# A change to a kernel

A Trainium2 kernel in raw Bass for eight cores. Each change is traced through the code before it is run; then its result is given, and at the end why.

## The inputs

From the reference program:

~~~python
kernel_name = 'mk_prb_d1_jaxref_1024_84a341'
def setup_inputs(seed: int = 0):
    np.random.seed(seed)
    _w = jnp.asarray
    def _L0_attn_setup():
        import jax, jax.numpy as jnp
        import numpy as np
        SCALE = 1024 ** (-0.5)
        key = jax.random.key(seed)
        ks = jax.random.split(key, 5)
        b, s, d = (4, 4096, 1024)
        x = jax.random.normal(ks[0], (b, s, d), dtype=jnp.float32)
        w_std = (2.0 / (d + d)) ** 0.5
        Wq = jax.random.normal(ks[1], (d, d), dtype=jnp.float32) * w_std
        Wk = jax.random.normal(ks[2], (d, d), dtype=jnp.float32) * w_std
        Wv = jax.random.normal(ks[3], (d, d), dtype=jnp.float32) * w_std
        Wr = jax.random.normal(ks[4], (d, d), dtype=jnp.float32) * w_std
        return {'x': x, 'Wq': Wq, 'Wk': Wk, 'Wv': Wv, 'Wr': Wr}
    _L0_attn_in = _L0_attn_setup()
    def _L0_ffn_setup():
        import jax, jax.numpy as jnp
        import numpy as np
        HIDDEN = 1024
        INNER = 4096
        def _weight_quant(w):
            scale = 1.0 / jnp.clip(jnp.mean(jnp.abs(w)), 1e-05)
            wq = jnp.clip(jnp.round(w * scale), -1.0, 1.0) / scale
            return w + jax.lax.stop_gradient(wq - w)
        def _act_quant(x):
            scale = 127.0 / jnp.clip(jnp.max(jnp.abs(x), axis=-1, keepdims=True), 1e-05)
            xq = jnp.clip(jnp.round(x * scale), -128.0, 127.0) / scale
            return x + jax.lax.stop_gradient(xq - x)
        def _bitlinear(x, w):
            return jnp.einsum('bsi,oi->bso', _act_quant(x), _weight_quant(w))
        key = jax.random.key(seed)
        k0, k1, k2, k3 = jax.random.split(key, 4)
        x = jax.random.normal(k0, (4, 2048, HIDDEN), dtype=jnp.float32)
        w_gate = jax.random.normal(k1, (INNER, HIDDEN), dtype=jnp.float32) / np.sqrt(HIDDEN)
        w_up = jax.random.normal(k2, (INNER, HIDDEN), dtype=jnp.float32) / np.sqrt(HIDDEN)
        w_down = jax.random.normal(k3, (HIDDEN, INNER), dtype=jnp.float32) / np.sqrt(INNER)
        return {'x': x, 'w_gate': w_gate, 'w_up': w_up, 'w_down': w_down}
    _L0_ffn_in = _L0_ffn_setup()
    _d = {
        "L0_attn_x": _L0_attn_in["x"],
        "L0_attn_Wq": _L0_attn_in["Wq"],
        "L0_attn_Wk": _L0_attn_in["Wk"],
        "L0_attn_Wv": _L0_attn_in["Wv"],
        "L0_attn_Wr": _L0_attn_in["Wr"],
        "L0_ffn_w_gate": _L0_ffn_in["w_gate"],
        "L0_ffn_w_up": _L0_ffn_in["w_up"],
        "L0_ffn_w_down": _L0_ffn_in["w_down"],
    }
    _x0 = _d["L0_attn_x"]
    _d["L0_attn_x"] = jax.random.normal(jax.random.fold_in(jax.random.key(seed), 1), (16, 2048, 1024), dtype=_x0.dtype)
    del _x0
    return _d
~~~

## The kernel

This version passes the check below. Parts that the changes do not touch are left out, as marked.

~~~python
import numpy as np
import concourse.bass as bass
import concourse.mybir as mybir
from concourse.bass_utils import run_bass_kernel_spmd
from contextlib import ExitStack
F32 = mybir.dt.float32
BF16 = mybir.dt.bfloat16
FP8 = mybir.dt.float8e4
AF = mybir.ActivationFunctionType
ALU = mybir.AluOpType
AX = mybir.AxisListType
B = 2
S = 2048
D = 1024
I = 4096
TP = 128
NTB = S // TP
NT = B * NTB
SCALE = float(D) ** -0.5
EPS = 1e-5
# ... lines 21 to 27 stand in the diff
bn mv ln rstd xn16 tn xnT xnT_st
q q_max q_exp q_rec q_w2 q_sum gq
k p_max p_exp p_rec p_w2 k_sum gk_row gk_mm gk_col
cv_wq cv_wk cv_wv cv_wr wabs ws_red ws_mm ws_mean ws_inv
t_round t_low tern
wp0 wp1 wc0 wc1 wc_st0 wc_st1 wc_ld
xq_ld0 xq_ld1 xc xm xinv xs cgu xr xi tx xiT
gu g h hm hx hinv hs hr hq hq_st
hq_ld0 hq_ld1 th hqT xt_ld0 xt_ld1 xr_ld0 xr_ld1 c z cd d y y_st0 y_st1""".split()
def build_nc():
    nc = bass.Bass("TRN2", target_bir_lowering=False, dynamic_dma_scratch_size=2048)
    x_h = nc.dram_tensor("x", [NT * TP, D], F32, kind="ExternalInput").ap()
    wq_h = nc.dram_tensor("wq", [D, D], F32, kind="ExternalInput").ap()
    wk_h = nc.dram_tensor("wk", [D, D], F32, kind="ExternalInput").ap()
    wvT_h = nc.dram_tensor("wvT", [D, D], F32, kind="ExternalInput").ap()
    wr_h = nc.dram_tensor("wr", [D, D], F32, kind="ExternalInput").ap()
    wgT_h = nc.dram_tensor("wgT", [D, I], F32, kind="ExternalInput").ap()
    wuT_h = nc.dram_tensor("wuT", [D, I], F32, kind="ExternalInput").ap()
    wdT_h = nc.dram_tensor("wdT", [I, D], F32, kind="ExternalInput").ap()
    y_h = nc.dram_tensor("y", [NT * TP, D], F32, kind="ExternalOutput").ap()
    xnT_h = nc.dram_tensor("xnT_s", [NT * TP, D], BF16, kind="Internal").ap()
    hq_h = nc.dram_tensor("hq_s", [NT * TP, I], BF16, kind="Internal").ap()
    wc1_h = nc.dram_tensor("wc1_s", [128, 8 * D], BF16, kind="Internal").ap()
    def sb(name, shape, dtype, off_kb):
        return nc.alloc_sbuf_tensor_at(name, shape, dtype, offset=int(off_kb * KB)).ap()
# ... lines 53 to 62 left out
    wmean = sb("wmean", [128, 4], F32, 4.21875)
    winv = sb("winv", [128, 4], F32, 4.25)
    gkcol = sb("gkcol", [128, 16], F32, 4.28125)
    bnst = cut(sb("bnst", [128, 24], F32, 4.34375), 2, 12)
    hm4 = sb("hm4", [128, 4], F32, 4.4375)
    mv = sb("mv", [128, 2 * NT], F32, 4.46875)
    cgu = sb("cgu", [128, 2 * NT], F32, 4.71875)
    def column(name, i):
        return sb(name, [128, NT], F32, 4.96875 + 0.125 * i)
    lnv, rstd, qneg, qsum, qrec = [column(n, i) for i, n in enumerate(
        ("lnv", "rstd", "qneg", "qsum", "qrec"))]
    pneg, psum_, prec, xmax, xinv, xsc = [column(n, 5 + i) for i, n in enumerate(
        ("pneg", "psum_", "prec", "xmax", "xinv", "xsc"))]
    hmax, hinv, hsc, cdv = [column(n, 11 + i) for i, n in enumerate(
        ("hmax", "hinv", "hsc", "cdv"))]
    wg8 = sb("wg8", [128, 8 * I], FP8, 8.25)
    wu8 = sb("wu8", [128, 8 * I], FP8, 40.25)
    wq_sb = sb("wq_sb", [128, 8 * D], BF16, 40.25)
# ... lines 81 to 87 stand in the diff
    h_sb = sb("h_sb", [128, I], F32, 120.25)
    wk_sb = [sb("wk0_sb", [128, 8 * D], BF16, 136.25), sb("wk1_sb", [128, 8 * D], BF16, 40.25)]
    wc_sb = sb("wc_sb", [128, 8 * D], BF16, 136.25)
    wring = cut(sb("wring", [128, NW * D], F32, 152.25), NW, D)
    xring = cut(sb("xring", [128, 4 * D], F32, 176.25), 4, D)
    tlow = cut(sb("tlow", [128, 2 * D], BF16, 192.25), 2, D)
    junk = sb("junk", [128, D], BF16, 196.25)
    gqbc = cut(sb("gqbc", [128, 2 * D], F32, 198.25), 2, D)
    e_sb = cut(sb("e_sb", [128, 2 * D], F32, 206.25), 2, D)
    w2 = cut(sb("w2", [128, 2 * D], BF16, 214.25), 2, D)
    xc = sb("xc", [128, D], F32, 198.25)
    g_sb = cut(sb("g_sb", [128, 2 * 512], F32, 202.25), 2, 512)
# ... lines 100 to 103 left out
    hqT_b = sb("hqT_b", [128, I], BF16, 8.25)
    P01 = nc.alloc_psum_tensor("P01", [128, D], F32).ap()
    P23 = nc.alloc_psum_tensor("P23", [128, D], F32).ap()
    P45 = nc.alloc_psum_tensor("P45", [128, D], F32).ap()
# ... lines 108 to 110 left out
    pair = [P01, P23]
# ... lines 112 to 114 left out
    def half(ap, i):
        return ap[:, i * 512:(i + 1) * 512]
    def blk(ap, k):
        return ap[:, k * 128:(k + 1) * 128]
    def col(ap, t):
        return ap[:, t:t + 1]
    def on_slot(n, t):
        return 16 * (t // n + 1)
    def hqT_home(q):
        return hqT_b if q >= NT - LAG and (q - (NT - LAG)) % 2 == 0 else hqT_a
    def piece_order():
        out = [("wq", k) for k in range(8)]
        for t in range(NT):
            out.append(("absg", t))
            if 18 <= t < 26:
                out.append(("wk", t - 18))
        for t in range(NT):
            out.append(("absu", t))
            if 3 <= t < 11:
# ... lines 134 to 149 stand in the diff
    POS = {p: i for i, p in enumerate(PIECES)}
# ... lines 151 to 157 stand in the diff
            return wvT_h[k * 128:(k + 1) * 128, :]
        if kind == "wr":
            return wr_h[(k % 8) * 128:(k % 8 + 1) * 128, :]
# ... lines 161 to 171 stand in the diff
    def piece_at(p):
        i = POS[p]
        return wring[i % NW], "w_ld%d" % (i % NW), 16 * (i // NW + 1)
    with ExitStack() as stack:
        M = {n: stack.enter_context(nc.semaphore(n)) for n in EVENTS}
        block = stack.enter_context(nc.Block())
        def sync_prog(e):
            pos = [0]
            def pieces_through(p):
                while pos[0] <= POS[p]:
                    i = pos[0]
                    if i >= NW:
                        name, value = piece_freed(PIECES[i - NW])
                        e.wait_ge(M[name], value)
                    e.dma_start(out=wring[i % NW], in_=piece_src(PIECES[i])).then_inc(
                        M["w_ld%d" % (i % NW)], 16)
                    pos[0] += 1
# ... lines 189 to 195 left out
            def down_loads(q):
# ... lines 197 to 199 left out
                else:
                    e.wait_ge(M["k_sum"], NT)
                    e.wait_ge(M["wc_st%d" % s], 4 * 16)
                    e.wait_ge(M["xnT_st"], 16 * NT)
                e.dma_start(out=xt[s], in_=xnT_h[rows(q), :]).then_inc(M["xt_ld%d" % s], 16)
                if q >= 2:
                    e.wait_ge(M["y_st%d" % s], on_slot(2, q - 2))
                e.dma_start(out=xring[2 + s], in_=x_h[rows(q), :]).then_inc(M["xr_ld%d" % s], 16)
                e.wait_ge(M["hq_st"], 16 * (q + 1))
                for r in range(4):
                    if 4 * q + r >= 2:
                        e.wait_ge(M["th"], 4 * q + r - 1)
                    e.dma_start(out=hqr[r % 2], in_=hq_h[rows(q), r * D:(r + 1) * D]).then_inc(
                        M["hq_ld%d" % (r % 2)], 16)
# ... lines 214 to 230 stand in the diff
            e.wait_ge(M["y_st1"], 16 * NTB)
        def gpsimd_prog(e):
            e.iota(iotat[:], [[1, 128]], channel_multiplier=-1,
                   allow_small_or_imprecise_dtypes=True).then_inc(M["iota"], 1)
        def vector_prog(e):
            e.memset(ones_b[:], 1.0).then_inc(M["consts"], 1)
            e.memset(ones_f[:], 1.0).then_inc(M["consts"], 1)
            e.memset(epsv[:], EPS).then_inc(M["consts"], 1)
            e.memset(magv[:], MAGIC).then_inc(M["consts"], 1)
            e.wait_ge(M["iota"], 1)
            e.tensor_single_scalar(ident[:], iotat[:], 0.0, ALU.is_equal).then_inc(M["consts"], 1)
            def moments(t):
                xb = xring[t % 4]
                e.wait_ge(M["x_ld%d" % (t % 4)], on_slot(4, t))
                for i in range(2):
                    e.bn_stats(bnst[t % 2][:, 6 * i:6 * i + 6], half(xb, i)).then_inc(M["bn"], 1)
                e.wait_ge(M["bn"], 2 * t + 2)
                e.bn_aggr(mv[:, 2 * t:2 * t + 2], bnst[t % 2]).then_inc(M["mv"], 1)
            def normalise(t):
                e.wait_ge(M["rstd"], t + 1)
                if t >= 2:
                    e.wait_ge(M["tn"], t - 1)
                e.tensor_scalar(xn16[t % 2], xring[t % 4], col(mv, 2 * t), col(rstd, t),
                                ALU.subtract, ALU.mult).then_inc(M["xn16"], 1)
            def to_bf16(p, home, event, scale):
                slot, sem, value = piece_at(p)
                e.wait_ge(M[sem], value)
                e.tensor_scalar_mul(home, slot, scale).then_inc(M[event], 1)
            def query_max(t):
                e.wait_ge(M["q"], t + 1)
                e.reduce_max(col(qneg, t), pair[t % 2][:], axis=AX.X,
                             negate=True).then_inc(M["q_max"], 1)
            def query_weighted(t):
                e.wait_ge(M["q_exp"], t + 1)
                e.reciprocal(col(qrec, t), col(qsum, t)).then_inc(M["q_rec"], 1)
# ... lines 266 to 268 left out
                e.scalar_tensor_tensor(w2[t % 2], pair[t % 2][:], col(qrec, t), e_sb[t % 2],
                                       ALU.mult, ALU.mult).then_inc(M["q_w2"], 1)
            def key_weight(n):
                b, k = divmod(n, 8)
                slot, sem, value = piece_at(("wk", n))
                e.wait_ge(M[sem], value)
                e.wait_ge(M["gq"], b + 1)
                e.tensor_tensor(wk_sb[b][:, k * D:(k + 1) * D], slot, gqbc[b],
                                ALU.mult).then_inc(M["cv_wk"], 1)
            def key_max(t):
                e.wait_ge(M["k"], t + 1)
                e.reduce_max(col(pneg, t), pair[t % 2][:], axis=AX.X,
                             negate=True).then_inc(M["p_max"], 1)
            def key_weighted(t):
                e.wait_ge(M["p_exp"], t + 1)
                e.reciprocal(col(prec, t), col(psum_, t)).then_inc(M["p_rec"], 1)
                e.wait_ge(M["p_rec"], t + 1)
                if t >= 2:
                    e.wait_ge(M["k_sum"], t - 1)
                else:
                    e.wait_ge(M["q_sum"], NT)
                e.scalar_tensor_tensor(w2[t % 2], pair[t % 2][:], col(prec, t), e_sb[t % 2],
                                       ALU.mult, ALU.mult).then_inc(M["p_w2"], 1)
            def weight_sum(i):
                e.wait_ge(M["wabs"], 32 * (i + 1))
                e.reduce_sum(col(wred, i), wsum[:, 32 * i:32 * i + 32],
                             axis=AX.X).then_inc(M["ws_red"], 1)
            def weight_mean(i):
                e.wait_ge(M["ws_mm"], i + 1)
                e.tensor_scalar(col(wmean, i), P7f[:, 0:1], 1.0 / (I * D), 1e-5, ALU.mult,
                                ALU.max).then_inc(M["ws_mean"], 1)
                e.wait_ge(M["ws_mean"], i + 1)
                e.reciprocal(col(winv, i), col(wmean, i)).then_inc(M["ws_inv"], 1)
            def ternary(kind, k):
                n = {"rndg": 0, "rndu": 32, "rndd": 64}[kind] + k
                slot, _, _ = piece_at((kind, k))
                e.wait_ge(M["t_round"], n + 1)
                if n >= 2:
                    e.wait_ge(M["tern"], n - 1)
                e.tensor_scalar(tlow[n % 2], slot, MAGIC, 1.0, ALU.subtract,
                                ALU.min).then_inc(M["t_low"], 1)
                if kind == "rndd":
# ... lines 311 to 317 stand in the diff
                                    saturate=False).then_inc(M["tern"], 1)
            def key_total(b):
                e.wait_ge(M["gk_mm"], b + 1)
                e.tensor_scalar_mul(gkcol[:, 8 * b:8 * b + 8], P6f[:, 0:8],
# ... lines 322 to 342 stand in the diff
            weight_sum(0)
            for t in range(NT):
# ... lines 345 to 373 stand in the diff
                                ALU.subtract, ALU.mult).then_inc(M["xc"], 1)
                e.wait_ge(M["xc"], t + 1)
                e.reduce_max(col(xmax, t), xc[:], axis=AX.X,
                             apply_absolute_value=True).then_inc(M["xm"], 1)
                e.wait_ge(M["xm"], t + 1)
                e.tensor_scalar(col(xinv, t), col(xmax, t), 1e-5, 1.0 / 127.0, ALU.max,
# ... lines 380 to 387 stand in the diff
                e.wait_ge(M["xr"], t + 1)
# ... lines 389 to 412 stand in the diff
                e.scalar_tensor_tensor(h_sb[:, jj * 512:(jj + 1) * 512], half(P23, jj % 2),
                                       col(cgu, 2 * t + 1), g_sb[n % 2], ALU.mult,
                                       ALU.mult).then_inc(M["h"], 1)
                if jj % 2 == 1:
                    r = jj // 2
                    e.wait_ge(M["h"], n + 1)
                    e.reduce_max(hm4[:, r:r + 1], h_sb[:, r * D:(r + 1) * D], axis=AX.X,
                                 apply_absolute_value=True).then_inc(M["hm"], 1)
            def quantise_h(t):
                e.wait_ge(M["hm"], 4 * t + 4)
                e.reduce_max(col(hmax, t), hm4[:], axis=AX.X).then_inc(M["hx"], 1)
                e.wait_ge(M["hx"], t + 1)
                e.tensor_scalar(col(hinv, t), col(hmax, t), 1e-5, 1.0 / 127.0, ALU.max,
                                ALU.mult).then_inc(M["hinv"], 1)
                e.wait_ge(M["hinv"], t + 1)
                e.reciprocal(col(hsc, t), col(hinv, t)).then_inc(M["hs"], 1)
# ... lines 429 to 431 left out
                for r in range(4):
                    hr = h_sb[:, r * D:(r + 1) * D]
                    e.tensor_scalar(hr, hr, col(hsc, t), MAGIC, ALU.mult,
                                    ALU.add).then_inc(M["hr"], 1)
                    e.wait_ge(M["hr"], 4 * t + r + 1)
                    e.tensor_scalar_sub(hq[:, r * D:(r + 1) * D], hr, MAGIC).then_inc(M["hq"], 1)
            def add_rows(q, i):
                if i == 0:
                    e.wait_ge(M["xr_ld%d" % (q % 2)], on_slot(2, q))
                    e.tensor_scalar_mul(col(cdv, q), col(hinv, q), wmean[:, 2:3]).then_inc(M["cd"], 1)
                e.wait_ge(M["c"], 2 * q + i + 1)
                xr = half(xring[2 + q % 2], i)
                e.tensor_tensor(xr, xr, half(P45, i), ALU.add).then_inc(M["z"], 1)
            def add_down(q):
                e.wait_ge(M["cd"], q + 1)
                for i in range(2):
                    e.wait_ge(M["d"], 2 * q + i + 1)
                    e.wait_ge(M["z"], 2 * q + i + 1)
# ... lines 450 to 474 stand in the diff
            for q in range(NT - LAG, NT):
                add_rows(q, 0)
                add_rows(q, 1)
                add_down(q)
        def scalar_prog(e):
            e.preload_act_table_set("natural_log_exp_and_others")
            def x_load(t):
                if t >= 4:
                    e.wait_ge(M["xn16"], t - 3)
                e.dma_start(out=xring[t % 4], in_=x_h[rows(t), :]).then_inc(
                    M["x_ld%d" % (t % 4)], 16)
            def inv_std(t):
                e.wait_ge(M["mv"], t + 1)
                e.activation(col(lnv, t), col(mv, 2 * t + 1), AF.Ln,
                             bias=epsv[:, 0:1]).then_inc(M["ln"], 1)
                e.wait_ge(M["ln"], t + 1)
                e.activation(col(rstd, t), col(lnv, t), AF.Exp, scale=-0.5).then_inc(M["rstd"], 1)
            def rows_out(t):
                e.wait_ge(M["tn"], t + 1)
                e.copy(xnT[t], tbank[t % 2][:]).then_inc(M["xnT"], 1)
            def rows_store(t):
                e.wait_ge(M["xnT"], t + 1)
                e.dma_start(out=xnT_h[rows(t), :], in_=xnT[t]).then_inc(M["xnT_st"], 16)
            def query_exp(t):
# ... lines 499 to 501 left out
                e.activation(e_sb[t % 2], pair[t % 2][:], AF.Exp, bias=col(qneg, t),
                             accum_out=col(qsum, t)).then_inc(M["q_exp"], 1)
            def key_exp(t):
                e.wait_ge(M["p_max"], t + 1)
                if t >= 2:
                    e.wait_ge(M["p_w2"], t - 1)
                e.activation(e_sb[t % 2], pair[t % 2][:], AF.Exp, bias=col(pneg, t),
                             accum_out=col(psum_, t)).then_inc(M["p_exp"], 1)
            def query_total(b):
                e.wait_ge(M["q_sum"], NTB * (b + 1))
                e.copy(gqbc[b], P45[:]).then_inc(M["gq"], 1)
            def key_row(b):
                e.wait_ge(M["k_sum"], NTB * (b + 1))
                e.copy(gqbc[b][0:1, :], P45[0:1, :]).then_inc(M["gk_row"], 1)
            def sum_abs(n):
                slot, sem, value = piece_at((("absg", "absu", "absd")[n // 32], n % 32))
                e.wait_ge(M[sem], value)
                if n:
                    e.wait_ge(M["wabs"], n)
                e.activation(junk[:], slot, AF.Abs, accum_out=col(wsum, n)).then_inc(M["wabs"], 1)
            def round_piece(n):
                i = n // 32
                slot, sem, value = piece_at((("rndg", "rndu", "rndd")[i], n % 32))
                e.wait_ge(M["ws_inv"], i + 1)
# ... lines 526 to 549 stand in the diff
                    query_total(1)
                if t == 17:
                    key_row(0)
                key_exp(t)
                sum_abs(32 + t)
# ... lines 555 to 568 stand in the diff
                    e.wait_ge(M["gu"], 8 * (t - 1))
                e.copy(xiT[t % 2], P7[:]).then_inc(M["xiT"], 1)
            def silu(t, jj):
                n = 8 * t + jj
                e.wait_ge(M["gu"], n + 1)
                if n >= 2:
                    e.wait_ge(M["h"], n - 1)
                e.activation(g_sb[n % 2], half(P01, jj % 2), AF.Silu,
                             scale=col(cgu, 2 * t)).then_inc(M["g"], 1)
            def hqT_out(q, r):
                e.wait_ge(M["th"], 4 * q + r + 1)
                if q:
                    e.wait_ge(M["d"], 2 * q if q < NT - LAG else 2 * (q - 1))
                e.copy(hqT_home(q)[:, r * D:(r + 1) * D], P6[:]).then_inc(M["hqT"], 1)
            def hq_store(t):
                e.wait_ge(M["hq"], 4 * t + 4)
                e.dma_start(out=hq_h[rows(t), :], in_=hq[:]).then_inc(M["hq_st"], 16)
            def y_store(q):
                e.wait_ge(M["y"], 2 * q + 2)
                e.dma_start(out=y_h[rows(q), :], in_=xring[2 + q % 2]).then_inc(
                    M["y_st%d" % (q % 2)], 16)
# ... lines 590 to 599 stand in the diff
                    if jj == 1 and t:
                        hq_store(t - 1)
                    if jj == 2 and q >= 1:
# ... lines 603 to 617 stand in the diff
                    hqT_out(q, r)
                y_store(q - 1)
            y_store(NT - 1)
        def tensor_prog(e):
            e.wait_ge(M["consts"], NCONST)
            def turned(bank, of, event):
                for k in range(8):
                    inst = e.transpose(blk(bank, k), blk(of, k), ident[:])
                inst.then_inc(M[event], 1)
            def turn_rows(t):
                e.wait_ge(M["xn16"], t + 1)
                if t >= 2:
                    e.wait_ge(M["xnT"], t - 1)
# ... lines 631 to 636 stand in the diff
                                        start=(k == 0), stop=(k == 7))
                inst.then_inc(M[event], 1)
            def query(t):
                e.wait_ge(M["xnT"], t + 1)
                if t >= 2:
                    e.wait_ge(M["q_w2"], t - 1)
                project(t, wq_sb, "q")
            def key(t):
                e.wait_ge(M["p_w2"] if t >= 2 else M["q_w2"], t - 1 if t >= 2 else NT - 1 + t)
                if t % NTB == 0:
                    e.wait_ge(M["cv_wk"], 8 * (t // NTB + 1))
                project(t, wk_sb[t // NTB], "k")
            def total(t, event):
                for i in range(2):
                    inst = e.matmul(half(P45, i), ones_b[:], half(w2[t % 2], i),
                                    start=(t % NTB == 0), stop=(t % NTB == NTB - 1))
                inst.then_inc(M[event], 1)
# ... lines 654 to 658 left out
            def key_sum(t):
                e.wait_ge(M["p_w2"], t + 1)
                if t == 0:
                    e.wait_ge(M["gq"], 2)
                if t == NTB:
                    e.wait_ge(M["gk_row"], 1)
                total(t, "k_sum")
            def weight_total(i):
                e.wait_ge(M["ws_red"], i + 1)
                e.matmul(P7f[:, 0:1], ones_f[:], col(wred, i), start=True,
                         stop=True).then_inc(M["ws_mm"], 1)
            def key_column(b):
                e.wait_ge(M["gk_row"], b + 1)
                for k in range(8):
                    inst = e.matmul(P6f[:, k:k + 1], blk(gqbc[b], k)[0:1, :], ones_f[0:1, 0:1],
# ... lines 674 to 684 stand in the diff
                key(t)
                if t == 0:
                    query_sum(NT - 1)
                else:
                    key_sum(t - 1)
                if t == 1:
                    weight_total(0)
                if t == 18:
                    key_column(0)
# ... lines 694 to 725 stand in the diff
                for k in range(8):
                    c = k * I + jj * 512
                    e.matmul(half(P01, jj % 2), blk(xiT[t % 2], k), wg8[:, c:c + 512],
                             start=(k == 0), stop=(k == 7))
                    inst = e.matmul(half(P23, jj % 2), blk(xiT[t % 2], k), wu8[:, c:c + 512],
                                    start=(k == 0), stop=(k == 7))
                inst.then_inc(M["gu"], 1)
            def turn_hidden(q, r):
                e.wait_ge(M["hq_ld%d" % (r % 2)], 16 * (2 * q + r // 2 + 1))
                if 4 * q + r:
                    e.wait_ge(M["hqT"], 4 * q + r)
                turned(P6, hqr[r % 2], "th")
            def rows_times_joint(q, i):
# ... lines 739 to 744 left out
                for k in range(8):
                    c = k * D + i * 512
                    inst = e.matmul(half(P45, i), blk(xt[q % 2], k), wc_sb[:, c:c + 512],
                                    start=(k == 0), stop=(k == 7))
                inst.then_inc(M["c"], 1)
            def down(q, turn_next):
                e.wait_ge(M["hqT"], 4 * q + 4)
                home = hqT_home(q)
                for i in range(2):
                    e.wait_ge(M["z"], 2 * q + i + 1)
                    for k in range(32):
                        c = k * D + i * 512
                        inst = e.matmul(half(P45, i), blk(home, k), wd8[:, c:c + 512],
                                        start=(k == 0), stop=(k == 31))
                        if k == 31:
                            inst.then_inc(M["d"], 1)
# ... lines 761 to 773 stand in the diff
                    if jj == 4 and t + 1 < NT:
                        turn_xi(t + 1)
                    if q >= 0 and jj in (5, 6):
                        rows_times_joint(q, jj - 5)
                if q == 0:
                    e.wait_ge(M["tern"], 96)
                if q >= 0:
                    down(q, t == NT - 1)
            for q in range(NT - LAG, NT):
                rows_times_joint(q, 0)
                rows_times_joint(q, 1)
                down(q, q + 1 < NT)
# ... lines 786 to 792 left out
def kernel(L0_attn_x, L0_attn_Wq, L0_attn_Wk, L0_attn_Wv, L0_attn_Wr,
           L0_ffn_w_gate, L0_ffn_w_up, L0_ffn_w_down):
    x = np.ascontiguousarray(np.asarray(L0_attn_x, dtype=np.float32))
    wq = np.ascontiguousarray(np.asarray(L0_attn_Wq, dtype=np.float32))
    wk = np.ascontiguousarray(np.asarray(L0_attn_Wk, dtype=np.float32))
    wvT = np.ascontiguousarray(np.asarray(L0_attn_Wv, dtype=np.float32).T)
    wr = np.ascontiguousarray(np.asarray(L0_attn_Wr, dtype=np.float32))
# ... lines 800 to 802 left out
    if not _NC_CACHE:
        _NC_CACHE.append(build_nc())
    nc = _NC_CACHE[0]
    in_maps = []
    for c in range(8):
        in_maps.append({
            "x": np.ascontiguousarray(x[2 * c:2 * c + 2].reshape(NT * TP, D)),
            "wq": wq, "wk": wk, "wvT": wvT, "wr": wr,
# ... lines 811 to 815 left out
~~~

## The check

Each version is built for the chip and then run in the instruction-level simulator with its race detector on. The run must end, and the outputs must be finite and agree with the reference within bounds. A version can fail by a data race, a semaphore race, a deadlock, NaN or inf, wrong values, a read of memory that it has not written, or a refusal by the build. The simulator fills memory that was never written with NaN and refuses most reads of bytes that still belong to an earlier tile.

## Change 1, to the kernel above

~~~diff
--- before.py
+++ after.py
@@ -21,7 +21,7 @@
 KB = 1024
 MAGIC = 1.5 * 2.0 ** 23
 NW = 6
-LAG = 5
+LAG = 9
 NCONST = 5
 EVENTS = """iota consts
 x_ld0 x_ld1 x_ld2 x_ld3 w_ld0 w_ld1 w_ld2 w_ld3 w_ld4 w_ld5
@@ -81,7 +81,7 @@
     xn16 = cut(sb("xn16", [128, 2 * D], BF16, 56.25), 2, D)
     xnT = cut(sb("xnT", [128, NT * D], BF16, 72.25), NT, D)
     wvT_sb = sb("wvT_sb", [128, 8 * D], BF16, 72.25)
-    wr_sb = [sb("wr0_sb", [128, 8 * D], BF16, 88.25), sb("wr1_sb", [128, 8 * D], BF16, 104.25)]
+    wr_sb = sb("wr_sb", [128, 8 * D], BF16, 88.25)
     wd8 = sb("wd8", [128, 32 * D], FP8, 72.25)
     hqT_a = sb("hqT_a", [128, I], BF16, 104.25)
     hq = sb("hq", [128, I], BF16, 112.25)
@@ -134,16 +134,15 @@
                 out.append(("wk", t + 5))
             if t >= 2:
                 out.append(("rndg", t - 2))
-            if 17 <= t < 25:
-                out.append(("wv", t - 17))
-            if 24 <= t:
-                out.append(("wr", t - 24))
-        out += [("rndg", 30), ("rndg", 31)] + [("rndu", k) for k in range(8)]
-        out += [("wr", 8 + k) for k in range(8)]
-        for m in range(8):
-            out.append(("wq2", m))
-            out += [("rndu", 8 + 3 * m + i) for i in range(3)]
-        out += [("absd", k) for k in range(32)]
+        out += [("rndg", 30), ("rndg", 31)] + [("rndu", k) for k in range(32)]
+        for jj in range(8):
+            out += [("wv", jj), ("wr", jj), ("absd", jj)]
+        for b in range(2):
+            for jj in range(8):
+                out += [("wq2", 8 * b + jj), ("absd", 8 + 16 * b + jj)]
+            if b == 0:
+                for jj in range(8):
+                    out += [("wr", 8 + jj), ("absd", 16 + jj)]
         out += [("rndd", k) for k in range(32)]
         return out
     PIECES = piece_order()
@@ -151,7 +150,7 @@
     def piece_src(p):
         kind, k = p
         if kind in ("wq", "wq2"):
-            return wq_h[k * 128:(k + 1) * 128, :]
+            return wq_h[(k % 8) * 128:(k % 8 + 1) * 128, :]
         if kind == "wk":
             return wk_h[(k % 8) * 128:(k % 8 + 1) * 128, :]
         if kind == "wv":
@@ -161,11 +160,11 @@
         if kind in ("absd", "rndd"):
             return wdT_h[k * 128:(k + 1) * 128, :]
         w = wgT_h if kind in ("absg", "rndg") else wuT_h
-        return w[(k // 4) * 128:(k // 4 + 1) * 128, (k % 4) * D:(k % 4 + 1) * D]
+        return w[(k % 8) * 128:(k % 8 + 1) * 128, (k // 8) * D:(k // 8 + 1) * D]
     def piece_freed(p):
         kind, k = p
         return {"wq": ("cv_wq", k + 1), "wk": ("cv_wk", k + 1), "wv": ("cv_wv", k + 1),
-                "wr": ("cv_wr", k + 1), "wq2": ("wc1", 2 * k + 2),
+                "wr": ("cv_wr", k + 1), "wq2": ("wc%d" % (k // 8), 2 * (k % 8) + 2),
                 "absg": ("wabs", k + 1), "absu": ("wabs", 32 + k + 1), "absd": ("wabs", 64 + k + 1),
                 "rndg": ("t_low", k + 1), "rndu": ("t_low", 32 + k + 1),
                 "rndd": ("t_low", 64 + k + 1)}[kind]
@@ -214,17 +213,17 @@
                 if q == NTB - 1:
                     e.wait_ge(M["c"], 2 * NTB)
                     e.dma_start(out=wc_sb[:], in_=wc1_h[:, :]).then_inc(M["wc_ld"], 16)
-            pieces_through(("wr", 15))
+            pieces_through(("absu", 8))
             x_again(0)
             x_again(1)
             pieces_through(("rndu", 31))
             for t in range(NT + LAG):
                 if t + 2 < NT:
                     x_again(t + 2)
-                if t < 2:
-                    pieces_through(("absd", 16 * t + 15))
-                elif t < 5:
-                    pieces_through(("rndd", min(31, 11 * (t - 2) + 10)))
+                if 1 <= t < 5:
+                    pieces_through(("absd", 8 * t - 1))
+                elif 5 <= t < 9:
+                    pieces_through(("rndd", 8 * (t - 5) + 7))
                 if t >= LAG:
                     down_loads(t - LAG)
             e.wait_ge(M["y_st0"], 16 * NTB)
@@ -311,7 +310,7 @@
                     home = wd8[:, k * D:(k + 1) * D]
                 else:
                     w8 = wg8 if kind == "rndg" else wu8
-                    c = (k // 4) * I + (k % 4) * D
+                    c = (k % 8) * I + (k // 8) * D
                     home = w8[:, c:c + D]
                 e.wait_ge(M["t_low"], n + 1)
                 e.tensor_scalar_max(home, tlow[n % 2], -1.0,
@@ -322,21 +321,25 @@
                                     1.0 / SCALE).then_inc(M["gk_col"], 1)
                 e.wait_ge(M["gk_col"], b + 1)
             def value_out(n):
-                b, k = divmod(n, 8)
-                to_bf16(("wr", n), wr_sb[b][:, k * D:(k + 1) * D], "cv_wr", col(gkcol, n))
+                k = n % 8
+                to_bf16(("wr", n), wr_sb[:, k * D:(k + 1) * D], "cv_wr", col(gkcol, n))
             moments(0)
             normalise(0)
             moments(1)
+            for k in range(4):
+                to_bf16(("wq", k), wq_sb[:, k * D:(k + 1) * D], "cv_wq", SCALE)
             normalise(1)
-            for k in range(8):
+            moments(2)
+            for k in range(4, 8):
                 to_bf16(("wq", k), wq_sb[:, k * D:(k + 1) * D], "cv_wq", SCALE)
-            moments(2)
+            normalise(2)
+            moments(3)
             for t in range(NT):
                 query_max(t)
                 if t + 3 < NT:
-                    moments(t + 3)
-                if t + 2 < NT:
-                    normalise(t + 2)
+                    normalise(t + 3)
+                if t + 4 < NT:
+                    moments(t + 4)
                 query_weighted(t)
                 if 18 <= t < 26:
                     key_weight(t - 18)
@@ -345,29 +348,13 @@
                 key_max(t)
                 if t == 1:
                     weight_mean(0)
+                if t >= 3:
+                    ternary("rndg", t - 3)
+                key_weighted(t)
                 if 3 <= t < 11:
                     key_weight(t + 5)
-                if t >= 3:
-                    ternary("rndg", t - 3)
                 if t == 19:
                     key_total(0)
-                if t == 17:
-                    e.wait_ge(M["xnT_st"], 16 * NT)
-                if 17 <= t < 25:
-                    k = t - 17
-                    to_bf16(("wv", k), wvT_sb[:, k * D:(k + 1) * D], "cv_wv", 1.0)
-                if 24 <= t:
-                    value_out(t - 24)
-                key_weighted(t)
-            weight_sum(1)
-            for k in (29, 30, 31):
-                ternary("rndg", k)
-            weight_mean(1)
-            for k in range(8):
-                ternary("rndu", k)
-            key_total(1)
-            for n in range(8, 16):
-                value_out(n)
             def quantise_x(t):
                 e.wait_ge(M["xq_ld%d" % (t % 2)], on_slot(2, t))
                 e.tensor_scalar(xc[:], xring[t % 2], col(mv, 2 * t), col(rstd, t),
@@ -380,8 +367,6 @@
                                 ALU.mult).then_inc(M["xinv"], 1)
                 e.wait_ge(M["xinv"], t + 1)
                 e.reciprocal(col(xsc, t), col(xinv, t)).then_inc(M["xs"], 1)
-                e.tensor_scalar_mul(cgu[:, 2 * t:2 * t + 2], wmean[:, 0:2],
-                                    col(xinv, t)).then_inc(M["cgu"], 1)
                 e.wait_ge(M["xs"], t + 1)
                 e.tensor_scalar(xc[:], xc[:], col(xsc, t), MAGIC, ALU.mult,
                                 ALU.add).then_inc(M["xr"], 1)
@@ -389,24 +374,28 @@
                 if t:
                     e.wait_ge(M["tx"], t)
                 e.tensor_scalar_sub(xi[:], xc[:], MAGIC).then_inc(M["xi"], 1)
-            for m in range(8):
-                slot, sem, value = piece_at(("wq2", m))
+            def row_scales(t):
+                e.tensor_scalar_mul(cgu[:, 2 * t:2 * t + 2], wmean[:, 0:2],
+                                    col(xinv, t)).then_inc(M["cgu"], 1)
+            def joint_out(b, m):
+                slot, sem, value = piece_at(("wq2", 8 * b + m))
                 e.wait_ge(M[sem], value)
-                e.wait_ge(M["wp0"], m + 1)
-                for i in range(2):
-                    c = m * D + i * 512
-                    e.tensor_tensor(wc_sb[:, c:c + 512], half(slot, i), half(P01, i),
-                                    ALU.add).then_inc(M["wc0"], 1)
-                e.wait_ge(M["wp1"], m + 1)
-                if m >= 2:
+                if b == 1 and m >= 2:
                     e.wait_ge(M["wc_st%d" % (m % 2)], on_slot(2, m - 2))
                 for i in range(2):
-                    e.tensor_tensor(half(w2[m % 2], i), half(slot, i), half(P23, i),
-                                    ALU.add).then_inc(M["wc1"], 1)
-                for i in range(3):
-                    ternary("rndu", 8 + 3 * m + i)
-                if m == 5:
-                    quantise_x(0)
+                    home = wc_sb[:, m * D:(m + 1) * D] if b == 0 else w2[m % 2]
+                    e.wait_ge(M["wp%d" % b], 2 * m + i + 1)
+                    e.tensor_tensor(half(home, i), half(slot, i), half(P45, i),
+                                    ALU.add).then_inc(M["wc%d" % b], 1)
+            weight_sum(1)
+            quantise_x(0)
+            weight_mean(1)
+            row_scales(0)
+            for k in (29, 30, 31):
+                ternary("rndg", k)
+            key_total(1)
+            for k in range(8):
+                ternary("rndu", k)
             def hidden(t, jj):
                 n = 8 * t + jj
                 e.wait_ge(M["g"], n + 1)
@@ -450,25 +439,29 @@
                     xr = half(xring[2 + q % 2], i)
                     e.scalar_tensor_tensor(xr, half(P45, i), col(cdv, q), xr, ALU.mult,
                                            ALU.add).then_inc(M["y"], 1)
-            rnd = [0]
             for t in range(NT):
                 q = t - LAG
-                if t == 2:
-                    weight_sum(2)
                 for jj in range(8):
+                    step = 8 * t + jj
                     hidden(t, jj)
-                    if jj == 1:
-                        if t == 2:
-                            weight_mean(2)
-                        if t + 1 < NT:
-                            quantise_x(t + 1)
+                    if jj == 1 and t + 1 < NT:
+                        quantise_x(t + 1)
+                        row_scales(t + 1)
+                    if t == 0 and jj % 2 == 0 and jj < 6:
+                        for k in range(8):
+                            ternary("rndu", 8 + 4 * jj + k)
+                    if t in (1, 3):
+                        value_out(4 * (t - 1) + jj)
+                    if t in (2, 4):
+                        joint_out(t // 2 - 1, jj)
+                    if step == 39:
+                        weight_sum(2)
+                    if step == 40:
+                        weight_mean(2)
+                    if 42 <= step < 74:
+                        ternary("rndd", step - 42)
                     if q >= 0 and jj in (5, 6):
                         add_rows(q, jj - 5)
-                    if 2 <= t < 5 and jj >= 2:
-                        for _ in range(2):
-                            if rnd[0] < min(32, 11 * (t - 1)):
-                                ternary("rndd", rnd[0])
-                                rnd[0] += 1
                 quantise_h(t)
                 if q >= 0:
                     add_down(q)
@@ -526,24 +519,37 @@
                 e.wait_ge(M[sem], value)
                 e.activation(slot, slot, AF.Identity, scale=col(winv, i),
                              bias=magv[:, 0:1]).then_inc(M["t_round"], 1)
+            def value_in(k):
+                slot, sem, value = piece_at(("wv", k))
+                e.wait_ge(M[sem], value)
+                e.copy(wvT_sb[:, k * D:(k + 1) * D], slot).then_inc(M["cv_wv"], 1)
+            def joint_store(m):
+                e.wait_ge(M["wc1"], 2 * m + 2)
+                e.dma_start(out=wc1_h[:, m * D:(m + 1) * D], in_=w2[m % 2]).then_inc(
+                    M["wc_st%d" % (m % 2)], 16)
             for t in range(4):
                 x_load(t)
             e.wait_ge(M["consts"], NCONST)
-            for t in range(3):
-                inv_std(t)
-                if t < 2:
-                    rows_out(t)
+            inv_std(0)
+            inv_std(1)
+            rows_out(0)
+            x_load(4)
+            inv_std(2)
+            rows_out(1)
+            x_load(5)
+            inv_std(3)
+            x_load(6)
             for t in range(NT):
                 if t == 17:
                     query_total(0)
                 query_exp(t)
-                if t + 3 < NT:
-                    inv_std(t + 3)
                 if t + 2 < NT:
                     rows_out(t + 2)
+                if t + 7 < NT:
+                    x_load(t + 7)
+                if t + 4 < NT:
+                    inv_std(t + 4)
                 sum_abs(t)
-                if t + 4 < NT:
-                    x_load(t + 4)
                 rows_store(t)
             for t in range(NT):
                 if t == 1:
@@ -555,14 +561,8 @@
                 if t >= 2:
                     round_piece(t - 2)
             key_row(1)
-            for n in range(30, 40):
-                round_piece(n)
-            for m in range(8):
-                for i in range(3):
-                    round_piece(40 + 3 * m + i)
-                e.wait_ge(M["wc1"], 2 * m + 2)
-                e.dma_start(out=wc1_h[:, m * D:(m + 1) * D], in_=w2[m % 2]).then_inc(
-                    M["wc_st%d" % (m % 2)], 16)
+            round_piece(30)
+            round_piece(31)
             def xi_out(t):
                 e.wait_ge(M["tx"], t + 1)
                 if t >= 2:
@@ -590,10 +590,15 @@
             e.wait_ge(M["cgu"], 1)
             e.preload_act_table_set("silu_and_others")
             xi_out(0)
-            done = [0, 0]
+            for k in range(8):
+                round_piece(32 + k)
             for t in range(NT):
                 q = t - LAG
                 for jj in range(8):
+                    step = 8 * t + jj
+                    if t == 0 and jj % 2 == 0 and jj < 6:
+                        for k in range(8):
+                            round_piece(40 + 4 * jj + k)
                     silu(t, jj)
                     if q >= 0 and jj < 4:
                         hqT_out(q, jj)
@@ -603,15 +608,16 @@
                         y_store(q - 1)
                     if jj == 4 and t + 1 < NT:
                         xi_out(t + 1)
-                    if t < 2:
-                        for _ in range(2):
-                            sum_abs(64 + done[0])
-                            done[0] += 1
-                    if 2 <= t < 5 and jj >= 1:
-                        for _ in range(2):
-                            if done[1] < min(32, 11 * (t - 1)):
-                                round_piece(64 + done[1])
-                                done[1] += 1
+                    if t == 1:
+                        value_in(jj)
+                    if 1 <= t < 5:
+                        sum_abs(64 + 8 * (t - 1) + jj)
+                    if t == 4 and jj:
+                        joint_store(jj - 1)
+                    if step == 40:
+                        joint_store(7)
+                    if 41 <= step < 73:
+                        round_piece(64 + step - 41)
             hq_store(NT - 1)
             for q in range(NT - LAG, NT):
                 for r in range(4):
@@ -631,6 +637,8 @@
                 turned(tbank[t % 2], xn16[t % 2], "tn")
             def project(t, w, event):
                 for k in range(8):
+                    if event == "q" and t == 0:
+                        e.wait_ge(M["cv_wq"], k + 1)
                     for i in range(2):
                         c = k * D + i * 512
                         inst = e.matmul(half(pair[t % 2], i), blk(xnT[t], k), w[:, c:c + 512],
@@ -674,11 +682,11 @@
                                     start=True, stop=True)
                 inst.then_inc(M["gk_mm"], 1)
             turn_rows(0)
-            e.wait_ge(M["cv_wq"], 8)
+            turn_rows(1)
             for t in range(NT):
-                if t + 1 < NT:
-                    turn_rows(t + 1)
                 query(t)
+                if t + 2 < NT:
+                    turn_rows(t + 2)
                 if t:
                     query_sum(t - 1)
             for t in range(NT):
@@ -694,32 +702,35 @@
             key_sum(NT - 1)
             weight_total(1)
             key_column(1)
-            e.wait_ge(M["cv_wv"], 8)
-            for m in range(8):
-                for b in range(2):
+            def joint(b, m):
+                if m == 0:
+                    e.wait_ge(M["cv_wv"], 8)
                     e.wait_ge(M["cv_wr"], 8 * (b + 1))
+                    e.wait_ge(M["gk_row"], 2)
+                for i in range(2):
                     if m:
-                        e.wait_ge(M["wc%d" % b], 2 * m)
-                    else:
-                        e.wait_ge(M["p_w2"], NT - 1 + b)
-                    for i in range(2):
-                        for k in range(8):
-                            c = k * D + i * 512
-                            inst = e.matmul(half(pair[b], i),
-                                            wvT_sb[:, k * D + m * 128:k * D + (m + 1) * 128],
-                                            wr_sb[b][:, c:c + 512], start=(k == 0), stop=(k == 7))
+                        e.wait_ge(M["wc%d" % b], 2 * m - 1 + i)
+                    elif b:
+                        e.wait_ge(M["wc0"], 15 + i)
+                    for k in range(8):
+                        c = k * D + i * 512
+                        inst = e.matmul(half(P45, i),
+                                        wvT_sb[:, k * D + m * 128:k * D + (m + 1) * 128],
+                                        wr_sb[:, c:c + 512], start=(k == 0), stop=(k == 7))
                     inst.then_inc(M["wp%d" % b], 1)
             def turn_xi(t):
                 e.wait_ge(M["xi"], t + 1)
                 if t:
                     e.wait_ge(M["xiT"], t)
-                if t <= 3:
-                    e.wait_ge(M["ws_mean"], 3 if t == 3 else 2)
+                if t in (0, 6):
+                    e.wait_ge(M["ws_mean"], 2 if t == 0 else 3)
                 turned(P7, xi, "tx")
             def gate_up(t, jj):
                 n = 8 * t + jj
                 if jj == 0:
                     e.wait_ge(M["xiT"], t + 1)
+                if t == 0 and jj % 2 == 0:
+                    e.wait_ge(M["tern"], 40 + 4 * jj)
                 if n >= 2:
                     e.wait_ge(M["g"], n - 1)
                     e.wait_ge(M["h"], n - 1)
@@ -761,13 +772,13 @@
                         if turn_next and k % 16 == 15:
                             turn_hidden(q + 1, 2 * i + k // 16)
             turn_xi(0)
-            e.wait_ge(M["tern"], 64)
-            e.wait_ge(M["wc1"], 16)
             for t in range(NT):
                 q = t - LAG
                 for jj in range(8):
                     gate_up(t, jj)
-                    if t == 2 and jj == 0:
+                    if t in (2, 4):
+                        joint(t // 2 - 1, jj)
+                    if t == 5 and jj == 0:
                         weight_total(2)
                     if q >= 0 and jj < 4:
                         turn_hidden(q, jj)
~~~

### Trace

1. The hunks in order.
- `LAG` goes from 5 to 9.
- The two `wr_sb` buffers become one at 88.25 KB.
- Piece order, `piece_src` and `piece_freed`: new order, new column layout for gate and up, `wq2` numbered 0..15.
- `sync_prog`: new `pieces_through` targets.
- `ternary` home columns become `(k % 8) * I + (k // 8) * D`.
- Vector prologue: `wq` conversion interleaved and `moments`/`normalise` shifted. The phase-two loop drops `wait_ge(M["xnT_st"], 16 * NT)` and the `wv`/`wr` conversions.
- `row_scales` is split off, `joint_out` uses P45, and new work sits in the main vector loop.
- Scalar: `value_in` and `joint_store` are added, and the load order changes.
- Tensor: per-k `cv_wq` waits, `joint` on P45, new `tern` and `ws_mean` waits.

2. Prologue: does anything wait in a circle? Vector `normalise(2)` needs `tn` 1, which `turn_rows(0)` gives. Scalar `x_load(6)` needs `xn16` 3, which follows `normalise(2)`. Trip 0: `normalise(3)` needs `rstd` 4, given by `inv_std(3)` before the loop, and `tn` 2 from `turn_rows(1)`. `rows_out(2)` needs `turn_rows(2)`, which follows `query(0)` and needs `xnT` 1. `x_load(7)` needs `xn16` 4, so slot 3 is free. A middle trip shifts these by one. No circle.

3. Piece flow. Sync sends `rndu` 31 only after `rndu` 25 is freed, and 25 falls in vector step t=0, jj=4 (k = 8+16+0..7). `quantise_x(0)` and `quantise_x(1)` use loads already issued. At t=1, `absd` 7 follows `wv` and `wr` 0..7, which `value_in`, `value_out` and `sum_abs` free in that same t. At t=4, `absd` 31 belongs to steps 32..39. At t=5, `rndd` 7 needs `rndd` 1 freed at step 43. `rndd` 31 is sent in sync trip 8 and consumed at step 73 (t=9, jj=1), and `down(0)` at the end of t=9 waits `tern` 96. The ring advances.

4. Column order: does `gate_up(0, jj)` read finished weights? `c = k * I + jj * 512`; `ternary` k covers block k // 8, so 8 pieces give 1024 columns, that is two jj. At jj=0 `tern` 40 is 32 gate plus 8 up; at jj=2 it is 48, reached by vector after `hidden(0,0)`. At jj=6 it is 64, from pieces issued at jj=4. Closed by `e.wait_ge(M["tern"], 40 + 4 * jj)`.

5. P45 in `joint`. `wp` rises once per half, so `2 * m + i + 1` matches. Half i of m waits `wc` ≥ 2m − 1 + i, which is the read of half i at m − 1. For b=1, m=0 the wait is `wc0` 15 and 16. The older P45 contents are read by `key_row(1)`, and `gk_row` 2 closes that. `add_rows` first uses P45 at t=9, after step 39. Closed.

6. Single `wr_sb`: `value_out(8)` at t=3 overwrites what `joint(0, 7)` reads. Vector has passed `joint_out(0, 7)`, which waits `wp0` 16. `wd8` spans 72.25–104.25 over `wvT_sb` and `wr_sb`; `rndd` starts at step 42, after `joint_out(1, 7)` waited `wp1` 16. Closed.

7. P7: `weight_total(2)` at t=5, jj=0 follows `gate_up(5,0)`, which waits `xiT` 6, so P7 has been read. `turn_xi(6)` waits `ws_mean` 3. Closed.

8. Now the removed wait. `xnT` starts at 72.25 KB with 32 × 2 KB, ending at 136.25. Its readers are the query and key matmuls and `e.dma_start(out=xnT_h[rows(t), :], in_=xnT[t]).then_inc(M["xnT_st"], 16)`. New writers of those bytes are:
- `value_in(k)`: 72.25–88.25, over `xnT[0..7]`, on scalar;
- `value_out`: 88.25–104.25, over `xnT[8..15]`;
- `hidden(0, 0)`: `h_sb` at 120.25–136.25, over `xnT[24..31]`.
Does anything order the stores before these writes?

9. The matmul side is ordered: `key_total(1)` on vector waits `gk_mm` 2, behind all keys on tensor, and scalar's `silu(0,0)` waits `gu` 1. The DMA side announces its completion through `xnT_st`. Before the change, vector waited `xnT_st` 512 at t == 17, covering its own `wv`, `wr` and `h_sb` writes. That line is deleted. The printed `value_in` waits only on its piece load; `value_out` likewise on its load (with `key_total` earlier); `hidden` on `g` and `gu`-derived counts.

10. Does scalar's own issue of the stores help? The Trainium skill, in its DMA page, says the ordering an author has is the completion semaphore; issue on the same queue is not completion. A store issued by scalar and a later `copy` on scalar are therefore not ordered by that issue.

11. Could another engine carry the count? The one printed wait left is `e.wait_ge(M["xnT_st"], 16 * NT)` in `down_loads`, whose first call is at sync trip t = 9. Everything scalar and vector need up to t=8 is issued by sync before that trip, so it cannot cover `hidden(0,0)` or t=1. Lines 189–195, which hold `x_again`, are left out. `x_again` refills `xring[0..1]`, outside 72.25–136.25, so its own destination gives no cause for an `xnT_st` wait, and the later wait in `down_loads` would be redundant if it had one. On the printed lines no path exists for `hidden(0, 0)`, which writes `h_sb`.

12. Weighing. Steps 2 to 7 show no deadlock, wrong column or bank conflict. Steps 8 to 11 leave `h_sb` written over bytes that store DMAs read, with nothing printed ordering them. Timing may leave the data intact, since the stores were issued a phase earlier, but a race detector needs an ordering edge. The earliest unordered write is likely `hidden(0, 0)` into `h_sb`, over `xnT[24]` and `xnT[25]`. The forecast is a data race; the doubt lies in the left-out `x_again`.

Verdict before the run: it fails with a data race (chance of passing: 15 in 100).

### Result

The version deadlocked.

~~~text
DeadlockException: Deadlock detected!
simulate(): machine quiescent with 5 timeline(s) still parked — deadlock:
  Core 0: DVE waits for ACT, ACT waits for SP, SP waits for DVE.
  Core 0: DVE is stuck at I-2098 (EventSemaphore, just before kernel.py:402): g (Sem167) is 0 and must be >= 1. ACT I-5615 (Activation, kernel.py:576) would add 1, but comes 6 instructions after I-5609, where ACT is stuck; 255 more instructions would add to it.
  Core 0: ACT is stuck at I-5609 (EventSemaphore, just before kernel.py:520): w_ld2 (Sem108) is 352 and must be >= 368. SP I-371 (DMACopy, kernel.py:185) would add 16, but comes 1 instruction after I-370, where SP is stuck; 20 more instructions would add to it.
  Core 0: SP is stuck at I-370 (EventSemaphore, just before kernel.py:185): t_low (Sem146) is 40 and must be >= 41. DVE I-2102 (TensorScalarPtr, kernel.py:307) would add 1, but comes 4 instructions after I-2098, where DVE is stuck; 55 more instructions would add to it.
  Core 0: PL is stuck at I-18218 (EventSemaphore, just after kernel.py:232): barrier_Pool_Activation_PE_DVE_SP_gather (Sem96) is 0 and must be >= 4. ACT I-18209 (Drain, just after kernel.py:588) would add 1, but comes 1644 instructions after I-5609, where ACT is stuck; 3 more instructions would add to it.
  Core 0: PE is stuck at I-8962 (EventSemaphore, just before kernel.py:739): tern (Sem147) is 40 and must be >= 48. DVE I-2104 (TensorScalarPtr, kernel.py:316) would add 1, but comes 6 instructions after I-2098, where DVE is stuck; 55 more instructions would add to it.
~~~

## Trying a fix

At t=0, jj=0 ACT calls `round_piece(40)` to `round_piece(47)` before `silu(0, 0)`. `round_piece(46)` reads `rndu` 14, piece 134: slot 134 % 6 = 2, count 16 * (22 + 1) = 368, ACT's wait. SP may load it only after `rndu` 8 is freed, `t_low` 41. DVE gives that in `ternary("rndu", 8)`, behind `hidden(0, 0)`, which waits `g` 1 from the blocked `silu`. PE's `tern` 48 and the final barrier only follow. Eight rounds ahead of DVE exceed the six slots; the added ACT order set this off. The `silu` must come first, as `hidden` does on DVE; one move cures jj=0, 2 and 4. Separately, steps 8 to 11 found the deleted `xnT_st` wait: one DVE wait before `hidden(0, 0)` covers `h_sb`, `hq`, `wr_sb` and, through `h`, `value_in`.

~~~diff
--- before.py
+++ after.py
@@ -389,4 +389,5 @@
                                     ALU.add).then_inc(M["wc%d" % b], 1)
             weight_sum(1)
+            e.wait_ge(M["xnT_st"], 16 * NT)
             quantise_x(0)
             weight_mean(1)
@@ -597,8 +598,8 @@
                 for jj in range(8):
                     step = 8 * t + jj
+                    silu(t, jj)
                     if t == 0 and jj % 2 == 0 and jj < 6:
                         for k in range(8):
                             round_piece(40 + 4 * jj + k)
-                    silu(t, jj)
                     if q >= 0 and jj < 4:
                         hqT_out(q, jj)
~~~

`silu(0, 0)` needs only `gate_up(0, 0)`, at `tern` 40. DVE then passes `hidden(0, 0)` and frees slots while ACT rounds; `tern` reaches 48, 56 and 64 before `gate_up` at jj=2, 4 and 6. All stores are issued before the restored wait, so it closes no circle. The doubt lies in code not yet reached, the joint product and the longer lag, and in left-out buffer addresses. Their counts balance, so a pass is likely. Chance of passing: 82 in 100.

The patched version passed the check.

The run confirms that with `silu` first the program ends with right values and no race reported; the patched version was not run on a chip. It cures the hang and keeps the change's batches of eight. The `xnT_st` wait was not tested alone. It holds `quantise_x(0)`, which writes none of `xnT`, until every store has landed; directly before `hidden(0, 0)` would also do. For the hang the `silu` need not come first, as the try says it must: DVE's `ternary` batch before `hidden`, with ACT's order kept, would cure it too.

## Why change 1 failed

By the code, a batch taken from a ring may exceed the ring only if the engine that frees slots can run meanwhile. Before the change ACT rounded three `rndu` pieces per m, DVE turned three, and no `hidden` or `silu` stood between them. These are in-order queues waiting on semaphores, so by the code a chip would hang too.

The trace in hindsight. Step 3 went wrong. It says `rndu` 25 is freed in "vector step t=0, jj=4" and that "The ring advances", which assumes that DVE reaches those `ternary` calls. It never set ACT's eight `round_piece` calls before `silu` against the six slots. Step 4 leaned on the same calls for `tern` 48.

Steps 8 to 12 named the dropped `xnT_st` wait. No run shows that race: the failing run parked before the first write into `h_sb`, and the patched version has the wait back. The suspicion is likely sound, but it rests on the left-out lines 189 to 195 holding no such wait, and it ranks after the hang. Step 12's "Steps 2 to 7 show no deadlock" is false. Its claim that `hidden(0, 0)` writes over `xnT[24]` and `xnT[25]` is false too: that call writes 512 fp32 columns, 2 KB, which covers `xnT[24]` alone. Step 8's list of writers leaves out `hq`, at 112.25 KB over `xnT[20..23]`, which `quantise_h(0)` writes.

To carry over. When a change batches the consumption of pieces from a ring of loaded slots, compare the batch with the ring's size, and check that the engine that frees a slot is not itself waiting for something the consuming engine issues after the batch.
